# Two transformer decoder layers, the second with a top-two expert mixture

A Trainium2 kernel in Tile, and a series of changes to it. Each change is traced through the code, then its result is given.

For each of eight batches the kernel runs four attentions, a feed-forward block, layer norms and router logits, keeping most weights of this phase in `wpool` and the results in `acc`, `xT` and `logits`. Each attention computes the scores twice: the first pass takes the row maxima, which are transposed and added into a spare row of `q`, so that the second pass yields shifted scores for `Exp`. A column of ones in `v_sp` makes the value matmul also produce the softmax denominators. After the batch loop all pools but `const` are closed, others open, and every expert is applied to all tokens, scaled by `comb` and summed into `acc` before the last norm. Slots shared by tag and dependencies tracked on tiles order the engines and the DMA queues.

## The inputs

The reference program's inputs, by name, type and shape:

~~~text
x: float32 [8, 256, 256]
ctx_1024: float32 [8, 256, 256]
L0_xattn_mmha_wq: float32 [256, 256]
L0_xattn_mmha_wq_b: float32 [256]
L0_xattn_mmha_wk: float32 [256, 256]
L0_xattn_mmha_wk_b: float32 [256]
L0_xattn_mmha_wv: float32 [256, 256]
L0_xattn_mmha_wv_b: float32 [256]
L0_xattn_mmha_wo: float32 [256, 256]
L0_xattn_mmha_wo_b: float32 [256]
L0_xattn_mha_wq: float32 [256, 256]
L0_xattn_mha_wq_b: float32 [256]
L0_xattn_mha_wk: float32 [256, 256]
L0_xattn_mha_wk_b: float32 [256]
L0_xattn_mha_wv: float32 [256, 256]
L0_xattn_mha_wv_b: float32 [256]
L0_xattn_mha_wo: float32 [256, 256]
L0_xattn_mha_wo_b: float32 [256]
L0_xattn_ln1_g: float32 [256]
L0_xattn_ln1_b: float32 [256]
L0_xattn_ln2_g: float32 [256]
L0_xattn_ln2_b: float32 [256]
L0_xattn_ln3_g: float32 [256]
L0_xattn_ln3_b: float32 [256]
L0_xattn_ffn_w1: float32 [256, 1024]
L0_xattn_ffn_b1: float32 [1024]
L0_xattn_ffn_w2: float32 [1024, 256]
L0_xattn_ffn_b2: float32 [256]
L1_xattn_sa_wq: float32 [256, 256]
L1_xattn_sa_bq: float32 [256]
L1_xattn_sa_wk: float32 [256, 256]
L1_xattn_sa_bk: float32 [256]
L1_xattn_sa_wv: float32 [256, 256]
L1_xattn_sa_bv: float32 [256]
L1_xattn_sa_wo: float32 [256, 256]
L1_xattn_sa_bo: float32 [256]
L1_xattn_ca_wq: float32 [256, 256]
L1_xattn_ca_bq: float32 [256]
L1_xattn_ca_wk: float32 [256, 256]
L1_xattn_ca_bk: float32 [256]
L1_xattn_ca_wv: float32 [256, 256]
L1_xattn_ca_bv: float32 [256]
L1_xattn_ca_wo: float32 [256, 256]
L1_xattn_ca_bo: float32 [256]
L1_xattn_ln1_g: float32 [256]
L1_xattn_ln1_b: float32 [256]
L1_xattn_ln2_g: float32 [256]
L1_xattn_ln2_b: float32 [256]
L1_xattn_ln3_g: float32 [256]
L1_xattn_ln3_b: float32 [256]
L1_xattn_router_w: float32 [256, 8]
L1_xattn_router_b: float32 [8]
L1_xattn_e_w1: float32 [8, 256, 1024]
L1_xattn_e_b1: float32 [8, 1024]
L1_xattn_e_w2: float32 [8, 1024, 256]
L1_xattn_e_b2: float32 [8, 256]
~~~

## The kernel

This version passes the check below.

~~~python
from contextlib import ExitStack
import concourse.bass as bass
import concourse.tile as tile
from concourse import mybir
from concourse.bass import ts
from concourse.masks import make_causal_mask, make_identity
from concourse._compat import with_exitstack
FP = mybir.dt.float32
AF = mybir.ActivationFunctionType
ALU = mybir.AluOpType
AX = mybir.AxisListType
PSUM = bass.MemoryType.PSUM
P = 128
B, S, D = 8, 256, 256
H, DK = 16, 16
NT = S // P
NC = D // P
HG = 4
FF = 1024
NF = FF // P
NE = 8
TILES = B * NT
EPS = 1e-5
MASKED = -1e30
ISQ = 0.25
ATTN = [
    [f"L0_xattn_mmha_{w}" for w in ("wq", "wq_b", "wk", "wk_b", "wv", "wv_b", "wo", "wo_b")],
    [f"L0_xattn_mha_{w}" for w in ("wq", "wq_b", "wk", "wk_b", "wv", "wv_b", "wo", "wo_b")],
    [f"L1_xattn_sa_{w}" for w in ("wq", "bq", "wk", "bk", "wv", "bv", "wo", "bo")],
    [f"L1_xattn_ca_{w}" for w in ("wq", "bq", "wk", "bk", "wv", "bv", "wo", "bo")],
]
V_BQ, V_BK, V_LN, V_B1, V_EB1 = 0, 16, 32, 44, 52
V_ROWS = V_EB1 + NE * NF
@with_exitstack
def decoder_layers(ctx: ExitStack, tc: tile.TileContext, a: dict, out: bass.AP):
    nc = tc.nc
    const = ctx.enter_context(tc.tile_pool(name="const", bufs=1))
    def ctile(name, shape):
        return const.tile(shape, FP, name=name, tag=name)
    x_in = a["x"].rearrange("b (t p) d -> b p t d", p=P)
    ctx_in = a["ctx_1024"].rearrange("b (t p) d -> b p t d", p=P)
    ident = ctile("ident", [P, P])
    make_identity(nc, ident)
    nhalf = ctile("nhalf", [P, NT])
    nc.gpsimd.memset(nhalf, -0.5)
    vT = ctile("vT", [P, V_ROWS])
    acc = ctile("acc", [P, TILES, D])
    xT = ctile("xT", [P, NC, B * S])
    logits = ctile("logits", [P, TILES, NE])
    comb = ctile("comb", [P, TILES, NE])
    w1_first = ctile("w1_first", [P, NC, FF])
    eb2 = ctile("eb2", [NE, D])
    rw = ctile("rw", [P, NC, NE])
    rb = ctile("rb", [P, NE])
    def row_tile(pool, name):
        t = pool.tile([P, D], FP, name="r_" + name, tag="r_" + name)
        nc.scalar.dma_start(out=t, in_=a[name].partition_broadcast(P))
        return t
    def load_w1(e, w1):
        nc.sync.dma_start(out=w1, in_=a["L1_xattn_e_w1"][e].rearrange("(c p) f -> p c f", p=P))
        return w1
    def load_expert(e):
        w1 = w1_first
        if e:
            w1 = load_w1(e, moe_w.tile([P, NC, FF], FP, name=f"w1_{e}", tag="w1"))
        w2 = moe_w.tile([P, NF, D], FP, name=f"w2_{e}", tag="w2")
        nc.sync.dma_start(out=w2, in_=a["L1_xattn_e_w2"][e].rearrange("(f p) d -> p f d", p=P))
        return w1, w2
    def ln_stats(pool, x, n):
        st = pool.tile([P, n, 6], FP, name="ln_st", tag="ln_st")
        mv = pool.tile([P, n, 2], FP, name="ln_mv", tag="ln_mv")
        rs = pool.tile([P, n], FP, name="ln_rs", tag="ln_rs")
        for t in range(n):
            nc.vector.bn_stats(st[:, t, :], x[:, t, :])
            nc.vector.bn_aggr(mv[:, t, :], st[:, t, :])
        nc.gpsimd.tensor_scalar(rs, mv[:, :, 1], EPS, None, ALU.add)
        nc.gpsimd.tensor_tensor(rs, rs, nhalf[:, :n], ALU.pow)
        return mv, rs
    def ln_apply(y, x, mv, rs, n):
        for t in range(n):
            nc.vector.tensor_scalar(
                y[:, t, :], x[:, t, :], mv[:, t, 0:1], rs[:, t : t + 1], ALU.subtract, ALU.mult
            )
    def over_tiles(row, n):
        return row.unsqueeze(1).to_broadcast([P, n, D])
    with ExitStack() as st:
        wpool = st.enter_context(tc.tile_pool(name="wpool", bufs=1))
        stage = st.enter_context(tc.tile_pool(name="stage", bufs=1))
        work = st.enter_context(tc.tile_pool(name="work", bufs=2))
        probs = st.enter_context(tc.tile_pool(name="probs", bufs=4))
        ps_g = st.enter_context(tc.tile_pool(name="ps_g", bufs=2, space=PSUM))
        ps_s = st.enter_context(tc.tile_pool(name="ps_s", bufs=2, space=PSUM))
        ps_o = st.enter_context(tc.tile_pool(name="ps_o", bufs=2, space=PSUM))
        def wtile(name, shape):
            return wpool.tile(shape, FP, name=name, tag=name)
        def gtile(shape, name):
            return ps_g.tile(shape, FP, name=name, tag="g")
        def load_batch(b):
            xb = work.tile([P, NT, D], FP, name=f"x_{b}", tag="x_in")
            nc.sync.dma_start(out=xb, in_=x_in[b])
            cb = work.tile([P, NT, D], FP, name=f"c_{b}", tag="c_in", bufs=1)
            nc.sync.dma_start(out=cb, in_=ctx_in[b])
            return xb, cb
        first = load_batch(0)
        vrows = stage.tile([P, P], FP, name="vrows", tag="raw")
        nc.gpsimd.memset(vrows, 0.0)
        for i, names in enumerate(ATTN):
            for at, name in ((V_BQ, names[1]), (V_BK, names[3])):
                nc.scalar.dma_start(
                    out=vrows[at + 4 * i : at + 4 * i + 4, :].rearrange("g (j r) -> g j r", r=32)[
                        :, :, 0:DK
                    ],
                    in_=a[name].rearrange("(g j d) -> g j d", j=4, d=DK),
                )
        for i in range(3):
            for k, part in enumerate("gb"):
                at = V_LN + 4 * i + 2 * k
                nc.scalar.dma_start(
                    out=vrows[at : at + 2, :],
                    in_=a[f"L0_xattn_ln{i + 1}_{part}"].rearrange("(c p) -> c p", p=P),
                )
        nc.scalar.dma_start(
            out=vrows[V_B1 : V_B1 + NF, :], in_=a["L0_xattn_ffn_b1"].rearrange("(f p) -> f p", p=P)
        )
        nc.scalar.dma_start(
            out=vrows[V_EB1:V_ROWS, :], in_=a["L1_xattn_e_b1"].rearrange("e (f p) -> (e f) p", p=P)
        )
        vps = gtile([P, P], "vps")
        nc.tensor.transpose(vps, vrows, ident)
        nc.vector.tensor_copy(vT, vps[:, :V_ROWS])
        one16 = wtile("one16", [P, 1])
        nc.vector.tensor_reduce(
            one16, ident.rearrange("p (j r) -> p j r", r=32)[:, :, 16], AX.X, ALU.add
        )
        nc.vector.tensor_scalar(
            vT[:, V_BK : V_BK + 16], vT[:, V_BK : V_BK + 16], one16, None, ALU.add
        )
        def load_attention(i):
            names = ATTN[i]
            w = {}
            for k, name in (("q", names[0]), ("k", names[2])):
                raw = stage.tile([P, NC, H, DK], FP, name=f"raw_{k}{i}", tag="raw")
                nc.sync.dma_start(
                    out=raw, in_=a[name].rearrange("(c p) (h d) -> p c h d", p=P, d=DK)
                )
                wide = wtile(f"w{k}{i}", [P, NC, H, 32])
                nc.gpsimd.memset(wide, 0.0)
                for c in range(NC):
                    nc.gpsimd.tensor_copy(wide[:, c, :, 0:DK], raw[:, c, :, :])
                w[k] = wide.rearrange("p c h r -> p c (h r)")
            for k, name in (("v", names[4]), ("o", names[6])):
                w[k] = wtile(f"w{k}{i}", [P, NC, D])
                nc.sync.dma_start(out=w[k], in_=a[name].rearrange("(c p) d -> p c d", p=P))
            w["bv"] = row_tile(wpool, names[5])
            w["bo"] = row_tile(wpool, names[7])
            return w
        aw = [load_attention(0), load_attention(1)]
        f1 = wtile("f1", [P, NC, FF])
        nc.sync.dma_start(out=f1, in_=a["L0_xattn_ffn_w1"].rearrange("(c p) f -> p c f", p=P))
        f2 = wtile("f2", [P, NF, D])
        nc.sync.dma_start(out=f2, in_=a["L0_xattn_ffn_w2"].rearrange("(f p) d -> p f d", p=P))
        fb2 = row_tile(wpool, "L0_xattn_ffn_b2")
        aw += [load_attention(2), load_attention(3)]
        ln_rows = {}
        for i in (1, 2, 3):
            for part in "gb":
                ln_rows[i, part] = row_tile(const if i == 3 else wpool, f"L1_xattn_ln{i}_{part}")
        nc.scalar.dma_start(out=rw, in_=a["L1_xattn_router_w"].rearrange("(c p) e -> p c e", p=P))
        nc.scalar.dma_start(out=rb, in_=a["L1_xattn_router_b"].partition_broadcast(P))
        nc.scalar.dma_start(out=eb2, in_=a["L1_xattn_e_b2"])
        load_w1(0, w1_first)
        cmask = wtile("cmask", [P, P])
        make_causal_mask(nc, cmask, mask_val=MASKED)
        cmaskT = wtile("cmaskT", [P, P])
        nc.gpsimd.memset(cmaskT, 0.0)
        nc.gpsimd.affine_select(
            out=cmaskT,
            in_=cmaskT,
            compare_op=ALU.is_ge,
            fill=MASKED,
            base=0,
            pattern=[[1, P]],
            channel_multiplier=-1,
        )
        def add_mask(diag, mask):
            mask = mask.unsqueeze(1).unsqueeze(1).to_broadcast([P, 2, 2, P])
            nc.vector.tensor_tensor(diag, diag, mask, ALU.add)
        m_sp = [wtile(f"m_sp{i}", [P, HG, P]) for i in range(NT)]
        for t in m_sp:
            nc.gpsimd.memset(t, 0.0)
        v_sp = [wtile(f"v_sp{i}", [P, NT, H, 32]) for i in range(2)]
        for t in v_sp:
            nc.gpsimd.memset(t, 1.0)
        turn = [0]
        def transposed(src, dst, ln=None):
            ps = gtile([P, NC, S], "tps")
            for t in range(NT):
                for c in range(NC):
                    nc.tensor.transpose(ps[:, c, ts(t, P)], src[:, t, ts(c, P)], ident)
            if ln is None:
                nc.scalar.copy(dst, ps)
                return
            for c in range(NC):
                g, b = V_LN + 4 * ln + c, V_LN + 4 * ln + 2 + c
                nc.scalar.activation(
                    dst[:, c, :],
                    ps[:, c, :],
                    AF.Identity,
                    bias=vT[:, b : b + 1],
                    scale=vT[:, g : g + 1],
                )
        def attention(i, qT, kvT, xb, causal, y):
            w = aw[i]
            n = turn[0]
            turn[0] += 1
            q = work.tile([P, HG, S], FP, name="q", tag="q")
            k = work.tile([P, HG, S], FP, name="k", tag="k")
            v = v_sp[n % 2]
            for dst, wt, src, at in ((q, w["q"], qT, V_BQ), (k, w["k"], kvT, V_BK)):
                for hp in range(HG // 2):
                    ps = gtile([P, 2, S], "qk_ps")
                    for gi in range(2):
                        g = 2 * hp + gi
                        for c in range(NC):
                            nc.tensor.matmul(
                                ps[:, gi, :],
                                lhsT=wt[:, c, ts(g, P)],
                                rhs=src[:, c, :],
                                start=(c == 0),
                                stop=(c == NC - 1),
                            )
                    for gi in range(2):
                        g = 2 * hp + gi
                        bias = vT[:, at + 4 * i + g : at + 4 * i + g + 1]
                        if dst is q:
                            nc.scalar.activation(dst[:, g, :], ps[:, gi, :], AF.Identity, bias=bias)
                        else:
                            nc.vector.tensor_scalar(dst[:, g, :], ps[:, gi, :], bias, None, ALU.add)
            ps = gtile([P, NT, D], "v_ps")
            for t in range(NT):
                for c in range(NC):
                    nc.tensor.matmul(
                        ps[:, t, :],
                        lhsT=kvT[:, c, ts(t, P)],
                        rhs=w["v"][:, c, :],
                        start=(c == 0),
                        stop=(c == NC - 1),
                    )
            for t in range(NT):
                nc.vector.tensor_tensor(
                    v[:, t, :, 0:DK],
                    ps[:, t, :].rearrange("p (h d) -> p h d", d=DK),
                    w["bv"].rearrange("p (h d) -> p h d", d=DK),
                    ALU.add,
                )
            for qc in range(NT):
                nk = P if causal and qc == 0 else S
                m = m_sp[qc]
                mv = m.rearrange("p g (j r) -> p j g r", r=32)
                for hp in range(HG // 2):
                    for jp in range(2):
                        sc = ps_s.tile([P, 2, 2, S], FP, name="sc", tag="sc")
                        for gi in range(2):
                            for ji in range(2):
                                j, g = 2 * jp + ji, 2 * hp + gi
                                nc.tensor.matmul(
                                    sc[:, ji, gi, 0:nk],
                                    lhsT=q[32 * j : 32 * j + DK, g, ts(qc, P)],
                                    rhs=k[32 * j : 32 * j + DK, g, 0:nk],
                                    start=True,
                                    stop=True,
                                )
                        if causal:
                            add_mask(sc[:, :, :, ts(qc, P)], cmask)
                        nc.vector.tensor_reduce(
                            mv[:, 2 * jp : 2 * jp + 2, 2 * hp : 2 * hp + 2, 16],
                            sc[:, :, :, 0:nk],
                            AX.X,
                            ALU.max,
                            negate=True,
                        )
                mt = gtile([P, HG, P], "m_ps")
                for g in range(HG):
                    nc.tensor.transpose(mt[:, g, :], m[:, g, :], ident)
                nc.vector.tensor_tensor(q[:, :, ts(qc, P)], mt, q[:, :, ts(qc, P)], ALU.add)
            osum = work.tile([P, HG, S], FP, name="osum", tag="osum", bufs=1)
            for hp in range(HG // 2):
                o_ps = ps_o.tile([P, 2, S], FP, name="o_ps", tag="o")
                for jp in range(2):
                    pr = []
                    for kc in range(NT):
                        q0 = P if causal and kc == 1 else 0
                        sc = ps_s.tile([P, 2, 2, S], FP, name="sc", tag="sc")
                        for gi in range(2):
                            for ji in range(2):
                                j, g = 2 * jp + ji, 2 * hp + gi
                                nc.tensor.matmul(
                                    sc[:, ji, gi, q0:S],
                                    lhsT=k[32 * j : 32 * j + DK + 1, g, ts(kc, P)],
                                    rhs=q[32 * j : 32 * j + DK + 1, g, q0:S],
                                    start=True,
                                    stop=True,
                                )
                        if causal:
                            add_mask(sc[:, :, :, ts(kc, P)], cmaskT)
                        p = probs.tile([P, 2, 2, S], FP, name="p", tag="p")
                        nc.scalar.activation(p[:, :, :, q0:S], sc[:, :, :, q0:S], AF.Exp, scale=ISQ)
                        pr.append(p)
                    for gi in range(2):
                        for kc in range(NT):
                            q0 = P if causal and kc == 1 else 0
                            for ji in range(2):
                                j = 2 * jp + ji
                                nc.tensor.matmul(
                                    o_ps[32 * j : 32 * j + 32, gi, q0:S],
                                    lhsT=v[:, kc, 4 * (2 * hp + gi) + j, :],
                                    rhs=pr[kc][:, ji, gi, q0:S],
                                    start=(kc == 0),
                                    stop=(kc == NT - 1),
                                )
                nc.scalar.copy(osum[:, 2 * hp : 2 * hp + 2, :], o_ps)
            o = work.tile([P, NT, D], FP, name="o", tag="hn")
            for qc in range(NT):
                ps = gtile([P, HG, P], "o_tps")
                for g in range(HG):
                    nc.tensor.transpose(ps[:, g, :], osum[:, g, ts(qc, P)], ident)
                ps = ps.rearrange("p g (j r) -> p (g j) r", r=32)
                r = work.tile([P, H, 1], FP, name="r", tag="r")
                nc.vector.reciprocal(r, ps[:, :, DK : DK + 1])
                nc.vector.tensor_tensor(
                    o[:, qc, :].rearrange("p (h d) -> p h d", d=DK),
                    ps[:, :, 0:DK],
                    r.to_broadcast([P, H, DK]),
                    ALU.mult,
                )
            oT = work.tile([P, NC, S], FP, name="oT", tag="hT")
            transposed(o, oT)
            ps = gtile([P, NT, D], "wo_ps")
            for t in range(NT):
                for c in range(NC):
                    nc.tensor.matmul(
                        ps[:, t, :],
                        lhsT=oT[:, c, ts(t, P)],
                        rhs=w["o"][:, c, :],
                        start=(c == 0),
                        stop=(c == NC - 1),
                    )
            nc.vector.tensor_tensor(y, ps, xb, ALU.add)
        def with_bias(x, row):
            xb = work.tile([P, NT, D], FP, name="xb", tag="xb")
            nc.gpsimd.tensor_tensor(xb, x, over_tiles(row, NT), ALU.add)
            return xb
        def pre_ln(x, i):
            mv, rs = ln_stats(work, x, NT)
            hn = work.tile([P, NT, D], FP, name="hn", tag="hn")
            ln_apply(hn, x, mv, rs, NT)
            hT = work.tile([P, NC, S], FP, name="hT", tag="hT")
            transposed(hn, hT, ln=i)
            return hT
        def post_ln(y, i, dst):
            mv, rs = ln_stats(work, y, NT)
            hn = work.tile([P, NT, D], FP, name="hn", tag="hn")
            ln_apply(hn, y, mv, rs, NT)
            nc.gpsimd.tensor_tensor(hn, hn, over_tiles(ln_rows[i, "g"], NT), ALU.mult)
            nc.gpsimd.tensor_tensor(dst, hn, over_tiles(ln_rows[i, "b"], NT), ALU.add)
        def new_x(name):
            return work.tile([P, NT, D], FP, name=name, tag="x")
        for b in range(B):
            x, cb = first if b == 0 else load_batch(b)
            cT = work.tile([P, NC, S], FP, name="cT", tag="cT")
            transposed(cb, cT)
            hT = pre_ln(x, 0)
            y = new_x("x1")
            attention(0, hT, hT, with_bias(x, aw[0]["bo"]), True, y)
            x = y
            hT = pre_ln(x, 1)
            y = new_x("x2")
            attention(1, hT, cT, with_bias(x, aw[1]["bo"]), False, y)
            x = y
            hT = pre_ln(x, 2)
            xb = with_bias(x, fb2)
            f = work.tile([P, NF, S], FP, name="f", tag="f", bufs=1)
            for fp in range(NF // 2):
                ps = gtile([P, 2, S], "f_ps")
                for fi in range(2):
                    for c in range(NC):
                        nc.tensor.matmul(
                            ps[:, fi, :],
                            lhsT=f1[:, c, ts(2 * fp + fi, P)],
                            rhs=hT[:, c, :],
                            start=(c == 0),
                            stop=(c == NC - 1),
                        )
                for fi in range(2):
                    at = V_B1 + 2 * fp + fi
                    nc.vector.tensor_scalar(
                        f[:, 2 * fp + fi, :], ps[:, fi, :], vT[:, at : at + 1], 0.0, ALU.add, ALU.max
                    )
            ps = gtile([P, NT, D], "f2_ps")
            for t in range(NT):
                for fi in range(NF):
                    nc.tensor.matmul(
                        ps[:, t, :],
                        lhsT=f[:, fi, ts(t, P)],
                        rhs=f2[:, fi, :],
                        start=(fi == 0),
                        stop=(fi == NF - 1),
                    )
            x = new_x("x3")
            nc.vector.tensor_tensor(x, ps, xb, ALU.add)
            hT = work.tile([P, NC, S], FP, name="hT", tag="hT")
            transposed(x, hT)
            y = new_x("x4")
            attention(2, hT, hT, with_bias(x, aw[2]["bo"]), True, y)
            x = new_x("x5")
            post_ln(y, 1, x)
            hT = work.tile([P, NC, S], FP, name="hT", tag="hT")
            transposed(x, hT)
            y = new_x("x6")
            attention(3, hT, cT, with_bias(x, aw[3]["bo"]), False, y)
            x = acc[:, b * NT : (b + 1) * NT, :]
            post_ln(y, 2, x)
            transposed(x, xT[:, :, ts(b, S)])
            ps = gtile([P, NT, NE], "lg_ps")
            for t in range(NT):
                for c in range(NC):
                    nc.tensor.matmul(
                        ps[:, t, :],
                        lhsT=xT[:, c, ts(b * NT + t, P)],
                        rhs=rw[:, c, :],
                        start=(c == 0),
                        stop=(c == NC - 1),
                    )
            nc.vector.tensor_tensor(
                logits[:, b * NT : (b + 1) * NT, :],
                ps,
                rb.unsqueeze(1).to_broadcast([P, NT, NE]),
                ALU.add,
            )
    moe_w = ctx.enter_context(tc.tile_pool(name="moe_w", bufs=2))
    route = ctx.enter_context(tc.tile_pool(name="route", bufs=1))
    hpool = ctx.enter_context(tc.tile_pool(name="hpool", bufs=2))
    fin = ctx.enter_context(tc.tile_pool(name="fin", bufs=2))
    ps_h = ctx.enter_context(tc.tile_pool(name="ps_h", bufs=4, space=PSUM))
    ps_e = ctx.enter_context(tc.tile_pool(name="ps_e", bufs=3, space=PSUM))
    TB = 512
    NTB = B * S // TB
    weights = {0: load_expert(0)}
    def rt(name, n=NE):
        return route.tile([P, TILES, n], FP, name=name, tag=name)
    def wide(t):
        return t.to_broadcast([P, TILES, NE])
    def tt(o, x, y, op):
        nc.vector.tensor_tensor(o, x, y, op)
    rev = rt("rev")
    nc.gpsimd.iota(
        rev,
        pattern=[[0, TILES], [-1, NE]],
        base=NE,
        channel_multiplier=0,
        allow_small_or_imprecise_dtypes=True,
    )
    top, key, pw, pw2 = rt("top", 1), rt("key"), rt("pw"), rt("pw2")
    nc.vector.tensor_reduce(top, logits, AX.X, ALU.max)
    tt(pw, logits, wide(top), ALU.subtract)
    nc.scalar.activation(pw, pw, AF.Exp)
    nc.vector.tensor_reduce(top, pw, AX.X, ALU.add)
    nc.vector.reciprocal(top, top)
    tt(pw, pw, wide(top), ALU.mult)
    def pick(p, n):
        m, hot = rt(f"m{n}", 1), rt(f"hot{n}")
        nc.vector.tensor_reduce(m, p, AX.X, ALU.max)
        tt(key, p, wide(m), ALU.is_equal)
        tt(key, key, rev, ALU.mult)
        nc.vector.tensor_reduce(top, key, AX.X, ALU.max)
        tt(hot, key, wide(top), ALU.is_equal)
        return m, hot
    m1, hot1 = pick(pw, 1)
    nc.vector.scalar_tensor_tensor(pw2, hot1, -4.0, pw, ALU.mult, ALU.add)
    m2, hot2 = pick(pw2, 2)
    g1, g2 = rt("g1", 1), rt("g2", 1)
    tt(g2, m2, m1, ALU.subtract)
    nc.scalar.activation(g2, g2, AF.Exp)
    nc.vector.tensor_scalar(g1, g2, 1.0, None, ALU.add)
    nc.vector.reciprocal(g1, g1)
    tt(g2, g2, g1, ALU.mult)
    tt(hot1, hot1, wide(g1), ALU.mult)
    tt(hot2, hot2, wide(g2), ALU.mult)
    tt(comb, hot1, hot2, ALU.add)
    combT = route.tile([NE, B * S], FP, name="combT", tag="combT")
    for q4 in range(TILES // 4):
        ps = ps_h.tile([NE, 4, P], FP, name="cT_ps", tag="h")
        for i in range(4):
            nc.tensor.transpose(ps[:, i, :], comb[:, 4 * q4 + i, :], ident)
        nc.vector.tensor_copy(combT[:, ts(q4, 4 * P)], ps.rearrange("e i p -> e (i p)"))
    for t in range(TILES):
        ps = ps_e.tile([P, D], FP, name="b2_ps", tag="e")
        nc.tensor.matmul(ps, lhsT=combT[:, ts(t, P)], rhs=eb2, start=True, stop=True)
        tt(acc[:, t, :], ps, acc[:, t, :], ALU.add)
    def finish(t):
        y = acc[:, t : t + 1, :]
        mv, rs = ln_stats(fin, y, 1)
        o = fin.tile([P, 1, D], FP, name="o_fin", tag="o_fin")
        ln_apply(o, y, mv, rs, 1)
        nc.gpsimd.tensor_tensor(o[:, 0, :], o[:, 0, :], ln_rows[3, "g"], ALU.mult)
        nc.gpsimd.tensor_tensor(o[:, 0, :], o[:, 0, :], ln_rows[3, "b"], ALU.add)
        nc.sync.dma_start(out=out[t // NT, ts(t % NT, P), :], in_=o[:, 0, :])
    def second(e, tb, h):
        w2 = weights[e][1]
        for i in range(TB // P):
            t = tb * (TB // P) + i
            ps = ps_e.tile([P, D], FP, name="e_ps", tag="e")
            for f in range(NF):
                nc.tensor.matmul(
                    ps, lhsT=h[:, f, ts(i, P)], rhs=w2[:, f, :], start=(f == 0), stop=(f == NF - 1)
                )
            nc.vector.scalar_tensor_tensor(
                acc[:, t, :], ps, comb[:, t, e : e + 1], acc[:, t, :], ALU.mult, ALU.add
            )
            if e == NE - 1:
                finish(t)
    pending = None
    for e in range(NE):
        if e + 1 < NE:
            weights[e + 1] = load_expert(e + 1)
        w1 = weights[e][0]
        for tb in range(NTB):
            h = hpool.tile([P, NF, TB], FP, name="h", tag="h")
            for f in range(NF):
                ps = ps_h.tile([P, TB], FP, name="h_ps", tag="h")
                for c in range(NC):
                    nc.tensor.matmul(
                        ps,
                        lhsT=w1[:, c, ts(f, P)],
                        rhs=xT[:, c, ts(tb, TB)],
                        start=(c == 0),
                        stop=(c == NC - 1),
                    )
                at = V_EB1 + e * NF + f
                nc.scalar.activation(h[:, f, :], ps, AF.Gelu, bias=vT[:, at : at + 1])
            if pending is not None:
                second(*pending)
            pending = (e, tb, h)
    second(*pending)
def kernel(**inputs):
    import numpy as _np
    import concourse.bacc as _bacc
    from concourse.bass_utils import run_bass_kernel_spmd as _run
    nc = _bacc.Bacc("TRN2", target_bir_lowering=False, num_devices=1)
    arrays, args = {}, {}
    for name, value in inputs.items():
        v = _np.ascontiguousarray(value)
        arrays[f"in_{name}"] = v
        args[name] = nc.dram_tensor(
            f"in_{name}", v.shape, mybir.dt.from_np(v.dtype), kind="ExternalInput"
        ).ap()
    out = nc.dram_tensor("out_0", (B, S, D), FP, kind="ExternalOutput").ap()
    with tile.TileContext(nc) as tc:
        decoder_layers(tc, args, out)
    r = _run(nc, [arrays], core_ids=[0])
    return r.results[0]["out_0"]
~~~

## The check

Each version is built for the chip and then run in the instruction-level simulator with its race detector on. The run must end, and the outputs must be finite and agree with the reference within bounds. A version can fail by a data race (a PSUM bank conflict among them), a semaphore race, a deadlock, NaN or inf, wrong values, a read of memory that it has not written, or a refusal by the build. The simulator fills memory that was never written with NaN and refuses most reads of bytes that still belong to an earlier tile. Tile gives a tile its slot at its first write; tiles of one tag take their slots in the order in which the code first writes them, while other ready work may be reordered; a deadlock over slots is found when the kernel is built.

## Change 1, to the kernel above

~~~diff
--- before.py
+++ after.py
@@ -188,7 +188,7 @@
         m_sp = [wtile(f"m_sp{i}", [P, HG, P]) for i in range(NT)]
         for t in m_sp:
             nc.gpsimd.memset(t, 0.0)
-        v_sp = [wtile(f"v_sp{i}", [P, NT, H, 32]) for i in range(2)]
+        v_sp = [wtile(f"v_sp{i}", [P, NT, H, DK + 1]) for i in range(2)]
         for t in v_sp:
             nc.gpsimd.memset(t, 1.0)
         turn = [0]
~~~

The change narrows the last dimension of both `v_sp` tiles from 32 to `DK + 1` and leaves the code that reads them as it was. Two things are to be checked: whether the columns of `v[:, kc, ..., :]` match the partitions named in `o_ps[32 * j : 32 * j + 32, gi, q0:S]`, and whether every partition of `o_ps` that `nc.scalar.copy` moves into `osum` has been written.

`v` is one of the `v_sp` tiles, now `[P, NT, H, DK + 1]`, so `lhsT=v[:, kc, 4 * (2 * hp + gi) + j, :]` is 128 partitions by 17 columns. A matmul computes `lhsT.T @ rhs` (the Trainium skill, "TensorE: Matmul & The Clock Gate"), so the columns of `lhsT` become partitions of the output: 17 here. The destination `o_ps[32 * j : 32 * j + 32, gi, q0:S]` names 32 partitions. The two counts disagree already in the first value matmul of the first attention, where `hp`, `jp`, `gi`, `kc` and `ji` are all 0.

`nc.scalar.copy(osum[:, 2 * hp : 2 * hp + 2, :], o_ps)` reads all 128 partitions. Four values of `j` with 17 columns each supply 68 of them. Partitions 17 to 31 of each group of 32, 60 in all, would get no value, and the transposes of `osum` would read them.

That is a second fault, but the copy is traced after the matmuls, so the operand shapes are met first and the matmul cannot be built.

Verdict: the build refuses it.

Result: the version was refused by the build.

~~~text
AssertionError: matmul output partition dimension mismatch: expected 17 (lhsT free dimension), but got 32
  line 559, in kernel: decoder_layers(tc, args, out)
  line 374, in decoder_layers: attention(0, hT, hT, with_bias(x, aw[0]["bo"]), True, y)
  line 314, in attention: nc.tensor.matmul(
~~~

## Change 2, to the kernel above

~~~diff
--- before.py
+++ after.py
@@ -98,7 +98,7 @@
         def load_batch(b):
             xb = work.tile([P, NT, D], FP, name=f"x_{b}", tag="x_in")
             nc.sync.dma_start(out=xb, in_=x_in[b])
-            cb = work.tile([P, NT, D], FP, name=f"c_{b}", tag="c_in", bufs=1)
+            cb = work.tile([P, NT, D], FP, name=f"c_{b}", tag="c_in")
             nc.sync.dma_start(out=cb, in_=ctx_in[b])
             return xb, cb
         first = load_batch(0)
@@ -283,7 +283,7 @@
                 for g in range(HG):
                     nc.tensor.transpose(mt[:, g, :], m[:, g, :], ident)
                 nc.vector.tensor_tensor(q[:, :, ts(qc, P)], mt, q[:, :, ts(qc, P)], ALU.add)
-            osum = work.tile([P, HG, S], FP, name="osum", tag="osum", bufs=1)
+            osum = work.tile([P, HG, S], FP, name="osum", tag="osum")
             for hp in range(HG // 2):
                 o_ps = ps_o.tile([P, 2, S], FP, name="o_ps", tag="o")
                 for jp in range(2):
~~~

The change drops `bufs=1` from the tags `c_in` and `osum`, so that both take the two buffers that `work` gives by default. Two things are to be checked: whether `work` with its added slots fits in SBUF beside `const`, `wpool`, `stage` and `probs`, and whether each `cb` stays in its slot until `transposed(cb, cT)` has read it.

Per partition, `const` holds `acc` and `xT` at 16 KiB each, `w1_first` at 8 and about 5.1 of smaller tiles: 45.1 KiB. `wpool` holds four attention sets of 14 KiB, `f1` and `f2` at 8 each, `v_sp` 8, `m_sp` 4, norm rows 4, `fb2` 1 and the two masks 1 together: 90 KiB. `stage` takes 2.

In `work`, `q`, `k` and now `osum` take 8 KiB each; `x_in`, `c_in`, `hn`, `hT`, `xb`, `x` and `cT` take 4 each; `f` takes 8 and the small tiles 0.4: 60.4 KiB. These four pools reach 197.5 KiB. The Trainium skill, "SBUF — State Buffer", gives about 208 KiB usable, so about 10.5 remain. `probs` needs four slots of `[P, 2, 2, S]` fp32, 4 KiB each: 16 KiB. It does not fit.

A `cb` is read by the four transposes of `transposed(cb, cT)`, and its slot is released only after them, so that place holds. The allocation of `probs` is what fails.

Verdict: the build refuses it.

Result: the version was refused by the build.

~~~text
ValueError: Not enough space for pool "probs" with 16 kb per partition, max_allocated=0 in MemoryType.SB. There was 10.34375 kb per partition left
  Pool allocated at kernel.py:90
  line 559, in kernel: decoder_layers(tc, args, out)
~~~

## Change 3, to the kernel above

~~~diff
--- before.py
+++ after.py
@@ -98,11 +98,11 @@
         def load_batch(b):
             xb = work.tile([P, NT, D], FP, name=f"x_{b}", tag="x_in")
             nc.sync.dma_start(out=xb, in_=x_in[b])
-            cb = work.tile([P, NT, D], FP, name=f"c_{b}", tag="c_in", bufs=1)
+            cb = work.tile([P, NT, D], FP, name=f"c_{b}", tag="c_in")
             nc.sync.dma_start(out=cb, in_=ctx_in[b])
             return xb, cb
         first = load_batch(0)
-        vrows = stage.tile([P, P], FP, name="vrows", tag="raw")
+        vrows = wtile("vrows", [P, P])
         nc.gpsimd.memset(vrows, 0.0)
         for i, names in enumerate(ATTN):
             for at, name in ((V_BQ, names[1]), (V_BK, names[3])):
@@ -188,7 +188,7 @@
         m_sp = [wtile(f"m_sp{i}", [P, HG, P]) for i in range(NT)]
         for t in m_sp:
             nc.gpsimd.memset(t, 0.0)
-        v_sp = [wtile(f"v_sp{i}", [P, NT, H, 32]) for i in range(2)]
+        v_sp = [wtile(f"v_sp{i}", [P, NT, H, DK + 1]) for i in range(2)]
         for t in v_sp:
             nc.gpsimd.memset(t, 1.0)
         turn = [0]
@@ -283,9 +283,8 @@
                 for g in range(HG):
                     nc.tensor.transpose(mt[:, g, :], m[:, g, :], ident)
                 nc.vector.tensor_tensor(q[:, :, ts(qc, P)], mt, q[:, :, ts(qc, P)], ALU.add)
-            osum = work.tile([P, HG, S], FP, name="osum", tag="osum", bufs=1)
+            o_ps = [ps_o.tile([P, H, DK + 1], FP, name=f"o{qc}", tag="o") for qc in range(NT)]
             for hp in range(HG // 2):
-                o_ps = ps_o.tile([P, 2, S], FP, name="o_ps", tag="o")
                 for jp in range(2):
                     pr = []
                     for kc in range(NT):
@@ -307,29 +306,25 @@
                         nc.scalar.activation(p[:, :, :, q0:S], sc[:, :, :, q0:S], AF.Exp, scale=ISQ)
                         pr.append(p)
                     for gi in range(2):
-                        for kc in range(NT):
-                            q0 = P if causal and kc == 1 else 0
-                            for ji in range(2):
-                                j = 2 * jp + ji
-                                nc.tensor.matmul(
-                                    o_ps[32 * j : 32 * j + 32, gi, q0:S],
-                                    lhsT=v[:, kc, 4 * (2 * hp + gi) + j, :],
-                                    rhs=pr[kc][:, ji, gi, q0:S],
-                                    start=(kc == 0),
-                                    stop=(kc == NT - 1),
-                                )
-                nc.scalar.copy(osum[:, 2 * hp : 2 * hp + 2, :], o_ps)
+                        for ji in range(2):
+                            h = 4 * (2 * hp + gi) + 2 * jp + ji
+                            for qc in range(NT):
+                                kcs = range(1 if causal and qc == 0 else NT)
+                                for kc in kcs:
+                                    nc.tensor.matmul(
+                                        o_ps[qc][:, h, :],
+                                        lhsT=pr[kc][:, ji, gi, ts(qc, P)],
+                                        rhs=v[:, kc, h, :],
+                                        start=(kc == 0),
+                                        stop=(kc == kcs[-1]),
+                                    )
             o = work.tile([P, NT, D], FP, name="o", tag="hn")
             for qc in range(NT):
-                ps = gtile([P, HG, P], "o_tps")
-                for g in range(HG):
-                    nc.tensor.transpose(ps[:, g, :], osum[:, g, ts(qc, P)], ident)
-                ps = ps.rearrange("p g (j r) -> p (g j) r", r=32)
                 r = work.tile([P, H, 1], FP, name="r", tag="r")
-                nc.vector.reciprocal(r, ps[:, :, DK : DK + 1])
+                nc.vector.reciprocal(r, o_ps[qc][:, :, DK : DK + 1])
                 nc.vector.tensor_tensor(
                     o[:, qc, :].rearrange("p (h d) -> p h d", d=DK),
-                    ps[:, :, 0:DK],
+                    o_ps[qc][:, :, 0:DK],
                     r.to_broadcast([P, H, DK]),
                     ALU.mult,
                 )
~~~

The change swaps the operands of the value matmul so that queries lie on partitions, drops `osum` and its transposes, narrows `v_sp`, moves `vrows` to `wpool` and double-buffers `c_in`. Two things are to be checked: whether each `start=True` matmul into `o_ps[qc]` preserves the other heads' sums in that bank, and whether every slice of `pr[kc]` that is read was written by the `Exp` activation.

Each `o_ps[qc]` is `[P, H, DK + 1]` fp32, 1088 bytes, padded to a bank of its own. For one `h` and `qc`, the `kc` loop issues one or two matmuls, the first with `start=True`. By the Trainium skill, "PSUM — Partial Sum Buffer", that flag clears the written-bits of the whole bank in the quadrants that the matmul writes, here all four, and leaves its data. Accesses to one bank of a tile stay in code order, and matmuls complete in program order, so a head's group is finished before the next head clears the bits. The 16 heads use disjoint runs of 17 columns, so finished sums stay.

In the causal case `Exp` writes columns 0 to 255 of `pr[0]` and 128 to 255 of `pr[1]`. Query block 0 has `kcs` of length 1 and reads only `pr[0]`, columns 0 to 127. Block 1 reads columns 128 to 255 of both. Otherwise `q0` is 0 and everything is written.

Column 16 of `v` keeps its 1.0, because the bias add writes `0:DK`, so it sums the denominators. SBUF use falls by 5.25 KiB net.

Verdict: it passes the check.

Result: the version passed the check.

## Change 4, on top of change 3

~~~diff
--- before.py
+++ after.py
@@ -98,7 +98,7 @@
         def load_batch(b):
             xb = work.tile([P, NT, D], FP, name=f"x_{b}", tag="x_in")
             nc.sync.dma_start(out=xb, in_=x_in[b])
-            cb = work.tile([P, NT, D], FP, name=f"c_{b}", tag="c_in")
+            cb = work.tile([P, NT, D], FP, name=f"c_{b}", tag="c_in", bufs=1)
             nc.sync.dma_start(out=cb, in_=ctx_in[b])
             return xb, cb
         first = load_batch(0)
~~~

The change gives the tag `c_in` a single buffer, so that the `cb` tiles of successive batches share one slot. Two things are to be checked: whether the load of the next `cb` starts only after `transposed(cb, cT)` has read the previous one, and whether that wait on the `nc.sync` queue holds back no load on which the release of the slot depends.

A `cb` is accessed by its load and by the `NT * NC` = 4 transposes of `transposed(cb, cT)`. The attentions with `i` of 1 and 3 read `cT`, which has slots of its own. With one slot, the release of a `cb` depends on all five accesses, and the next `nc.sync.dma_start(out=cb, in_=ctx_in[b])` is the first write that takes the slot. That load therefore waits for the four reads.

In batch 0 the transposes need `cb`, `ident` and a slot of tag `g`. The one earlier `g` tile is `vps`, read by `nc.vector.tensor_copy(vT, vps[:, :V_ROWS])`; its input `vrows` is loaded on `nc.scalar`. So, for data, the only `nc.sync` load involved is that of `cb` itself.

In later batches the `g` slots lead back through earlier computation, which needs the weights and the `xb` and `cb` of batches up to the present one. All those loads stand in the code before the next `load_batch(b)`. Every dependence points backwards, and the wait closes no circle.

Verdict: it passes the check.

Result: the version passed the check.

## Change 5, on top of change 3

~~~diff
--- before.py
+++ after.py
@@ -102,7 +102,7 @@
             nc.sync.dma_start(out=cb, in_=ctx_in[b])
             return xb, cb
         first = load_batch(0)
-        vrows = wtile("vrows", [P, P])
+        vrows = stage.tile([P, P], FP, name="vrows", tag="raw")
         nc.gpsimd.memset(vrows, 0.0)
         for i, names in enumerate(ATTN):
             for at, name in ((V_BQ, names[1]), (V_BK, names[3])):
~~~

The change allocates `vrows` from `stage` under the tag `raw`, whose single slot the `raw` tiles of `load_attention` also use. Two things are to be checked: whether the first `raw` load starts only after `nc.tensor.transpose(vps, vrows, ident)` has read `vrows`, and whether that transpose and the loads into `vrows` depend on nothing that waits for the same slot.

`nc.gpsimd.memset(vrows, 0.0)` is the first write of `vrows` and stands before `load_attention(0)`, so `vrows` takes the `raw` slot first. The slot has 2048 bytes per partition, the size of `[P, NC, H, DK]`, and `vrows` needs 512. Its accessors are the memset, 8 + 6 + 1 + 1 = 16 loads, and the transpose into `vps`. The release depends on all 18, and the load of the first `raw` tile is the write that takes the slot, so it starts after the transpose has read.

The 16 loads are on `nc.scalar` and, for their data, need only the memset. The transpose needs `ident` and `vps`, the first tile of tag `g`, for which both slots are free. The waiting `raw` load is on `nc.sync`, another queue. On `nc.gpsimd` the memset of `vrows` comes before the copies into `wide` that need `raw`.

So `raw` waits for `vrows` and never the reverse. The eight `raw` tiles then follow one another, each released by its two `nc.gpsimd.tensor_copy` reads.

Verdict: it passes the check.

Result: the version passed the check.
